# Gated delta-rule attention with post-norm residual and feed-forward block

A Trainium2 kernel in raw Bass, and a series of changes to it. Each change is traced through the code, then its result is given.

`order` builds one list, `steps`, over groups of `GT = 512` tokens, each with four tiles of 128 and eight chunks of 64, and the engine bodies take their own parts of that list. The tensor engine projects a group, forms decay and score blocks and runs the chunk recurrence; its ring steps write three banks in turn, chosen by `ring_use[step] % 3` and counted by `ring_done`. The vector engine builds `nmat`, `amat`, `nv` and `rhs` and inverts the small blocks, which travel through `scratch` by DMA on the sync queue. The scalar engine applies exponentials and activations and copies PSUM results out, and GpSimd prepares masks, gates and scaled states. Buffers are reused across tiles and groups, and counting semaphores, together with the order of each engine's own queue, guard that reuse.

## The inputs

The reference program's inputs, by name, type and shape:

~~~text
L0_attn_x: float32 [1, 2048, 128]
L0_attn_Wq: float32 [128, 1024]
L0_attn_Wk: float32 [128, 1024]
L0_attn_Wv: float32 [128, 256]
L0_attn_Wa: float32 [128, 8]
L0_attn_Wb: float32 [128, 8]
L0_attn_Wg: float32 [128, 256]
L0_attn_Wo: float32 [256, 128]
L0_attn_A_log: float32 [8]
L0_attn_dt_bias: float32 [8]
L0_attn_conv_q: float32 [1024, 4]
L0_attn_conv_k: float32 [1024, 4]
L0_attn_conv_v: float32 [256, 4]
L0_attn_o_norm_w: float32 [32]
L0_ffn_k0: bool [256, 512]
L0_ffn_k1: bool [512, 512]
L0_ffn_k2: bool [512, 128]
L0_ffn_s0: float32 []
L0_ffn_s1: float32 []
L0_ffn_s2: float32 []
~~~

## The kernel

This version passes the check below. Parts that the changes do not touch are left out, as marked.

~~~python
from contextlib import ExitStack
import concourse.bass as bass
from concourse import mybir
F32 = mybir.dt.float32
F16 = mybir.dt.float16
U8 = mybir.dt.uint8
ALU = mybir.AluOpType
ACT = mybir.ActivationFunctionType
AX = mybir.AxisListType
P = 128
C = 64
B = 32
GT = 512
TPG = GT // P
CPG = GT // C
TAPS = 4
EPS = 1e-5
NEG = -1e30
EARLY = 36
LN_EXP = "natural_log_exp_and_others"
LN2 = 0.6931471805599453
def weave(a, b):
    at = sorted([((k + 0.5) / len(a), 0, k) for k in range(len(a))] + [((k + 0.5) / len(b), 1, k) for k in range(len(b))])
    return [(a, b)[which][k] for _, which, k in at]
def order(groups, heads):
    def project(s):
        if s >= groups:
            return []
        out = []
        for i in range(2 * heads):
            out += [("begin", s, i), ("proj", s, i)]
            if i >= 2:
                out.append(("norm2", s, i - 2))
        out += [("norm2", s, i) for i in (2 * heads - 2, 2 * heads - 1)]
        out += [(name, s, i) for i in (2 * heads, 2 * heads + 1) for name in ("begin", "proj")]
        return out + [("gate", s, jj) for jj in range(TPG // 2)]
    def prepare(s):
        if s >= groups:
            return []
        first = [("logs", s, 0)] + [("vals", s, jj) for jj in range(TPG // 2)]
        blocks = []
        for j in range(TPG):
            blocks.append(("decay", s, j))
            for hh in range(2):
                blocks.append(("scores", s, 2 * j + hh))
        blocks.append(("units", s, 0))
        if s > 0:
            blocks = weave(blocks, finish(s - 1, TPG - 1))
        invert = [("invert", s, t) for t in range(1, B)] + [("blocks", s, 0)]
        return first + blocks + weave(invert, project(s + 1)[:EARLY])
    def recur(s, j):
        c = 2 * j
        out = [("keys", s, c), ("keys", s, c + 1), ("read_half", s, c), ("read", s, c)]
        if j == 0:
            out += [("turn", s, 0), ("cross1", s, 0), ("cross2", s, 0)]
        out += [("solve", s, c), ("state_half", s, c), ("state", s, c), ("outs", s, c)]
        if j + 1 < TPG:
            out += [("turn", s, j + 1), ("cross1", s, j + 1)]
        out += [("read_half", s, c + 1), ("read", s, c + 1)]
        if j + 1 < TPG:
            out.append(("cross2", s, j + 1))
        return out + [("solve", s, c + 1), ("state_half", s, c + 1), ("state", s, c + 1), ("outs", s, c + 1)]
    def finish(s, j):
        return [(name, s, j) for name in ("rms", "gated", "turn_o", "mix", "ln1", "split", "up", "mid", "down", "ln2")]
    steps = project(0) + [("cum", 0, 0)] + prepare(0)
    for s in range(groups):
        ahead = project(s + 1)[EARLY:]
        n = -(-len(ahead) // TPG)
        for j in range(TPG):
            part = weave(ahead[j * n:(j + 1) * n], finish(s, j - 1) if j else [])
            steps += weave(recur(s, j), part)
        steps += prepare(s + 1)
    return steps + finish(groups - 1, TPG - 1)
def post_ln_block(nc, x, Wq, Wk, Wv, Wa, Wb, Wg, Wo, A_log, dt_bias, conv_q, conv_k, conv_v, o_norm_w,
                  k0, k1, k2, s0, s1, s2, out):
    T, D = x.shape
    H = A_log.shape[0]
    VD = Wv.shape[1] // H
    HV = H * VD
    F = k1.shape[0]
    assert D == P and Wq.shape[1] == H * P and HV == 2 * P and F == 4 * P and T % GT == 0
    NT = T // P
    NG = T // GT
    NP = 2 * H + 2
    HH = H // 2
    steps = order(NG, H)
    ring_use = {}
    for st in steps:
        name, s, i = st
        if name in ("logs", "gate", "vals", "decay", "scores", "cross1", "cross2", "keys", "turn_o", "mix", "split", "up", "mid", "down"):
            ring_use[st] = len(ring_use)
    ring_steps = list(ring_use)
    with ExitStack() as ctx:
        def sb(name, shape, dt=F32):
            return ctx.enter_context(nc.sbuf_tensor(name, shape, dt))
        def sem(name):
            return ctx.enter_context(nc.semaphore(name))
        bank = [ctx.enter_context(nc.psum_tensor(f"bank{i}", [P, 512], F32)) for i in range(8)]
# ... lines 99 to 185 left out
        scratch = nc.dram_tensor("scratch", (2, 2, P, B * B), F32, kind="Internal").ap()
# ... lines 187 to 226 left out
        NCONST = 12
        N_SMALL, N_W, N_MLP = 9, 3, 3
        def tile_heads(ap, tile):
            return ap[:, tile * H:(tile + 1) * H]
        def keys_of(buf, h):
            return buf[:, h, :, C:3 * C]
        def queries_of(buf, h):
            return buf[:, h, :, :].rearrange("p n (a t) -> p n a t", a=4)[:, :, 0:4:3, :]
        def over(ap, n):
            return ap.unsqueeze(len(ap.shape)).to_broadcast(list(ap.shape) + [n])
        def heads(ap):
            return ap.rearrange("p (h v) -> p h v", v=VD)
        def wait_ring(eng, step):
            eng.wait_ge(ring_done, ring_use[step] + 1)
            return ring_bank[ring_use[step] % 3]
        def bank_read(step):
# ... lines 243 to 252 left out
        def _(sp):
# ... lines 254 to 278 left out
            def to_units(s, j):
                sp.wait_ge(scores_done, 2 * (TPG * s + j) + 2)
                for b in range(4):
                    u = (4 * j + b) * H
                    sp.dma_start(scratch[0, s % 2, u:u + H, :].rearrange("h (i t) -> i h t", t=B),
                                 nmat[b * B:(b + 1) * B, j, :, b % 2 * B:(b % 2 + 1) * B]).then_inc(unit_out, 16)
            for name, s, i in steps:
                if name == "scores" and i % 2:
                    to_units(s, i // 2)
                elif name == "units":
                    sp.wait_ge(unit_out, 16 * 4 * TPG * (s + 1))
                    if s == 0:
                        sp.wait_ge(mlpw_done, 2)
# ... lines 292 to 295 left out
                elif name == "blocks":
                    sp.wait_ge(inv_step, 63 * (s + 1))
                    for j in range(TPG):
                        us = slice(4 * H * j, 4 * H * (j + 1))
                        sp.dma_start(scratch[1, s % 2, us], unit[us, :, :].rearrange("p i t -> p (i t)")
                                     ).then_inc(block_out[j], 16)
                    if s >= 1:
                        sp.wait_ge(solve_done, CPG * s)
                    sp.wait_ge(zero_done, 1)
                    for j in range(TPG):
# ... lines 306 to 320 left out
            for i in range(2):
                sp.wait_ge(stored[i], 16 * NT // 2)
            sp.wait_ge(unit_out, 16 * 4 * TPG * NG)
            for j in range(TPG):
                sp.wait_ge(block_out[j], 16 * NG)
        @block.gpsimd
        def _(pool):
            n_done = [0]
            def then_next(ins):
                n_done[0] += 1
                ins.then_inc(pool_done, 1)
                pool.wait_ge(pool_done, n_done[0])
# ... lines 333 to 365 left out
            nc.gpsimd.memset(umat[:, :, :, :], 0.0).then_inc(zero_done, 1)
            def mlp_weights(part):
                if part == 0:
                    pool.wait_ge(ld_mlp, 16 * N_MLP)
# ... lines 370 to 383 left out
                elif part < 7:
                    ks = slice(2 * (part - 5), 2 * (part - 4))
                    pool.wait_ge(mlpw_step, part - 2)
                    nc.gpsimd.tensor_scalar(w1[:, ks, :], w1[:, ks, :], s_work[:, 3:4], None, ALU.mult
                                            ).then_inc(mlpw_done, 1)
            def squares(s, i):
# ... lines 390 to 395 left out
                elif s > 0:
                    pool.wait_ge(ring_done, ring_use[("vals", s - 1, 1)] + 1)
                if w == 0:
                    src, dst = keys_of(kq[s % 2], m), sq[:, w, :].rearrange("p (n t) -> p n t", t=P)
                else:
                    src, dst = queries_of(kq[s % 2], m), sq[:, w, :].rearrange("p (n a t) -> p n a t", a=2, t=C)
                nc.gpsimd.tensor_tensor(dst, src, src, ALU.mult).then_inc(sq_done, 1)
            def gates(s, jj):
                pool.wait_ge(gate_act, TPG // 2 * s + jj + 1)
                both = gate[s % 2][:, 2 * jj:2 * jj + 2, :].rearrange("p a (h v) -> p (a h) v", v=VD)
                nc.gpsimd.tensor_tensor(both, both, onw[:, :].unsqueeze(1).to_broadcast([P, 2 * H, VD]), ALU.mult
                                        ).then_inc(gate_done, 1)
            def decay(s, j):
                tile = TPG * s + j
                if tile >= 1:
# ... lines 411 to 422 left out
            def stateg(c):
                if c > 0:
                    pool.wait_ge(state_done, c)
                nc.gpsimd.tensor_tensor(heads(state_g[:, :]), heads(state[:, c % 2, :]),
                                        over(tile_heads(decay_end[:, c % 2], c // 2), VD), ALU.mult
                                        ).then_inc(stateg_done, 1)
# ... lines 429 to 440 left out
        def _(act):
# ... lines 442 to 450 left out
            nc.scalar.activation(lnp, mag, ACT.Ln, bias=1.0).then_inc(lnp_done, 1)
            def cum():
                act.wait_ge(cum_ps, 1)
                nc.scalar.preload_act_table_set(LN_EXP)
                nc.scalar.activation(decay_kq[:, :, :], bank[5][:, P:3 * P].rearrange("p (a n) -> p a n", a=2), ACT.Exp)
                nc.scalar.activation(decay_end[:, :, :], bank[6][:, 0:2 * P].rearrange("p (a n) -> p a n", a=2),
                                     ACT.Exp).then_inc(dg_done, 1)
            def proj(s, i):
# ... lines 459 to 466 left out
                if s >= 2:
                    act.wait_ge(read_done, CPG * (s - 1))
                elif s == 1:
                    act.wait_ge(wtap_done, NP)
                if w == 0:
                    nc.scalar.activation(keys_of(kq[s % 2], m), ps.rearrange("p (n t) -> p n t", t=P), ACT.Silu
                                         ).then_inc(silu_done, 1)
                else:
                    nc.scalar.activation(queries_of(kq[s % 2], m), ps.rearrange("p (n a t) -> p n a t", a=2, t=C),
                                         ACT.Silu).then_inc(silu_done, 1)
            def gates(s, jj):
                ps = wait_ring(act, ("gate", s, jj))
                if s >= 2:
                    act.wait_ge(o_ready, TPG * (s - 1))
                nc.scalar.activation(gate[s % 2][:, 2 * jj:2 * jj + 2, :],
                                                ps[:, :].rearrange("p (a n) -> p a n", a=2), ACT.Silu
                                                ).then_inc(gate_act, 1)
            def logs(s):
                nc.scalar.preload_act_table_set(LN_EXP)
                act.wait_ge(n2_max, s + 1)
                if s >= 1:
                    act.wait_ge(cneg_done, s)
                nc.scalar.activation(lnn[:, :, :], lnn[:, :, :], ACT.Ln).then_inc(log_done, 1)
                act.wait_ge(log_done, s + 1)
                if s >= 1:
                    act.wait_ge(nv_done, TPG // 2 * s)
                if s >= 2:
                    act.wait_ge(rms_step, 3 * TPG * (s - 1))
                nc.scalar.activation(norm_k[:, :], lnn[:, 0, :], ACT.Exp, scale=0.5)
                nc.scalar.activation(inv_q[s % 2][:, :], lnn[:, 1, :], ACT.Exp, scale=-0.5).then_inc(norms_done, 1)
            def decay(s, j):
                tile = TPG * s + j
                act.wait_ge(darg_done, tile + 1)
                nc.scalar.activation(dec[:, tile % 2], dec[:, tile % 2], ACT.Exp).then_inc(dec_done, 1)
                act.wait_ge(dec_done, tile + 1)
                if s >= 1:
                    act.wait_ge(keyd_done, 2 * TPG * s)
                nc.scalar.activation(dend[:, j, :], dec[:, tile % 2, :, C - 1], ACT.Copy).then_inc(dend_done, 1)
            def cross1(s, j):
                tile = TPG * s + j
                ps = wait_ring(act, ("cross1", s, j))
                if tile >= 1:
                    act.wait_ge(ring_done, ring_use[("cross2", (tile - 1) // TPG, (tile - 1) % TPG)] + 1)
                for a in range(2):
                    rows = slice(C * a + B, C * a + C)
                    last = nc.scalar.activation(z21[rows], ps[rows, 0:HV].rearrange("p (h t) -> p h t", t=B), ACT.Copy)
                last.then_inc(z21_done, 1)
            def cross2(s, j):
                ps = wait_ring(act, ("cross2", s, j))
                for a in range(2):
                    rows = slice(C * a, C * a + B)
                    last = nc.scalar.activation(umat[rows, j, :, B:C],
                                                ps[rows, 0:HV].rearrange("p (h t) -> p h t", t=B), ACT.Copy,
                                                scale=-1.0)
                last.then_inc(u12_done, 1)
            def solve(s, i):
                c = CPG * s + i
                rows = slice(C * (c % 2), C * (c % 2) + C)
                act.wait_ge(solve_done, c + 1)
                if c >= 2:
                    act.wait_ge(outs_done, c - 1)
                nc.scalar.activation(sol[rows, :], solve_ps[rows, :], ACT.Copy).then_inc(sol_done, 1)
            def gated(s, j):
                tile = TPG * s + j
                nc.scalar.preload_act_table_set(LN_EXP)
                act.wait_ge(rms_step, 3 * tile + 3)
                nc.scalar.activation(orms[:, :], oss[:, :], ACT.Ln, scale=1.0 / VD, bias=eps[:, 0:1]
                                     ).then_inc(rms_ln, 1)
                act.wait_ge(rms_ln, tile + 1)
                nc.scalar.activation(orms[:, :], orms[:, :], ACT.Exp, scale=-0.5).then_inc(rms_done, 1)
            def turn_o(s, j):
                tile = TPG * s + j
                ps = wait_ring(act, ("turn_o", s, j))
                if tile >= 1:
                    act.wait_ge(ring_done, ring_use[("mix", (tile - 1) // TPG, (tile - 1) % TPG)] + 1)
                nc.scalar.activation(oT[:, :, :], ps[:, 0:HV].rearrange("p (a t) -> p a t", a=2), ACT.Copy
                                     ).then_inc(ot_done, 1)
            def ln1(s, j):
                tile = TPG * s + j
                nc.scalar.preload_act_table_set(LN_EXP)
                act.wait_ge(ln_step, 3 * tile + 3)
                nc.scalar.activation(rstd[:, :], mv[:, 1:2], ACT.Ln, bias=eps[:, 0:1]).then_inc(ln_ln, 1)
                act.wait_ge(ln_ln, tile + 1)
                nc.scalar.activation(rstd[:, :], rstd[:, :], ACT.Exp, scale=-0.5).then_inc(rstd_done, 1)
            def split(s, j):
                tile = TPG * s + j
                ps = wait_ring(act, ("split", s, j))
                if tile >= 1:
                    act.wait_ge(ring_done, ring_use[("up", (tile - 1) // TPG, (tile - 1) % TPG)] + 1)
                nc.scalar.activation(xh[:, 0, :], ps[:, 0:P], ACT.Copy).then_inc(xh_done, 1)
            def up(s, j):
                tile = TPG * s + j
                ps = wait_ring(act, ("up", s, j))
                if tile >= 1:
                    act.wait_ge(ring_done, ring_use[("mid", (tile - 1) // TPG, (tile - 1) % TPG)] + 1)
                nc.scalar.activation(h1[:, 0, :], ps[:, :], ACT.Relu).then_inc(h_hi, 1)
            def mid(s, j):
                tile = TPG * s + j
                ps = wait_ring(act, ("mid", s, j))
                if tile >= 1:
                    act.wait_ge(ring_done, ring_use[("down", (tile - 1) // TPG, (tile - 1) % TPG)] + 1)
                nc.scalar.activation(h2[:, 0, :], ps[:, :], ACT.Relu).then_inc(h_hi, 1)
            def ln2(s, j):
                tile = TPG * s + j
                nc.scalar.preload_act_table_set(LN_EXP)
                act.wait_ge(y_step, 3 * tile + 3)
                nc.scalar.activation(rstd[:, :], mv[:, 1:2], ACT.Ln, bias=eps[:, 0:1]).then_inc(y_ln, 1)
                act.wait_ge(y_ln, tile + 1)
                nc.scalar.activation(rstd[:, :], rstd[:, :], ACT.Exp, scale=-0.5).then_inc(y_rstd, 1)
# ... lines 576 to 586 left out
        def _(dve):
            n_done = [0]
            def then_next(ins):
                n_done[0] += 1
                ins.then_inc(dve_done, 1)
                dve.wait_ge(dve_done, n_done[0])
# ... lines 593 to 611 left out
            for i in range(NP):
                m, w = i // 2, i % 2
                src = wqk_raw[:, w, m * P:(m + 1) * P] if m < H else wv_raw[:, w * P:(w + 1) * P]
                dve.wait_ge(ld_taps[2 * (m // HH) + w if m < H else 4], 16)
                tap = taps_qk[:, w, m * TAPS * P:(m + 1) * TAPS * P] if m < H else taps_v[:, w * TAPS * P:(w + 1) * TAPS * P]
                vec.tensor_tensor(w_taps[:, i, :, :].rearrange("p j c -> p c j"), over(src, TAPS),
                                  tap.rearrange("p (c j) -> p c j", j=TAPS), ALU.mult).then_inc(wtap_done, 1)
            dve.wait_ge(lnp_done, 1)
            pre_ab = pre.rearrange("p (n k) -> p n k", k=2 * H)
            lnp_ab = lnp.rearrange("p (n k) -> p n k", k=2 * H)
            g_v = g[:, :].rearrange("p (n h) -> p n h", h=H)
            lnb_v = lnb[:, :].rearrange("p (n h) -> p n h", h=H)
            then_next(vec.scalar_tensor_tensor(out=g_v, in0=pre_ab[:, :, 0:H], scalar=0.0, in1=lnp_ab[:, :, 0:H],
                                               op0=ALU.max, op1=ALU.add))
            dve.wait_ge(ea_done, 1)
            then_next(vec.scalar_tensor_tensor(out=g_v, in0=g_v, scalar=-1.0,
                                               in1=neg_a[:, :].unsqueeze(1).to_broadcast([P, NT, H]),
                                               op0=ALU.mult, op1=ALU.mult))
            then_next(vec.scalar_tensor_tensor(out=lnb_v, in0=pre_ab[:, :, H:2 * H], scalar=0.0,
                                               in1=lnp_ab[:, :, H:2 * H], op0=ALU.min, op1=ALU.subtract
                                               ))
            vec.tensor_scalar(lnb[:, :], lnb[:, :], LN2, None, ALU.add).then_inc(g_done, 1)
            def cum():
                dve.wait_ge(g_done, 1)
                dve.wait_ge(dg_done, 1)
                vec.tensor_tensor(lnb[:, :], lnb[:, :], bank[5][:, 0:P], ALU.subtract).then_inc(lnb_done, 1)
            def logs(s):
                dve.wait_ge(n2_done, 2 * H * (s + 1))
                if s >= 1:
                    dve.wait_ge(norms_done, s)
                    dve.wait_ge(cneg_done, s)
                vec.tensor_copy(n2_rows, norm_bank[0:2 * H, :]).then_inc(rows_done, 1)
                ps = wait_ring(dve, ("logs", s, 0))
                vec.tensor_scalar(lnn[:, :, :].rearrange("p w (n m) -> p w n m", m=H),
                                  ps[:, 0:2 * TPG * H].rearrange("p (n m w) -> p w n m", m=H, w=2),
                                  1e-12, None, ALU.max).then_inc(n2_max, 1)
                dve.wait_ge(log_done, s + 1)
                if s >= 1:
                    dve.wait_ge(dmask_done, TPG * s)
                dve.wait_ge(lnb_done, 1)
                vec.tensor_tensor(cneg[:, :], lnb[:, TPG * H * s:TPG * H * (s + 1)], lnn[:, 0, :], ALU.subtract
                                  ).then_inc(cneg_done, 1)
            def vals(s, jj):
                ps = wait_ring(dve, ("vals", s, jj))
                dve.wait_ge(norms_done, s + 1)
                if s >= 1:
                    dve.wait_ge(rhs_done, CPG * s)
                vec.tensor_tensor(nv[:, 2 * jj:2 * jj + 2, :].rearrange("p a (h v) -> p (a h) v", v=VD),
                                             ps[:, :].rearrange("p (h v) -> p h v", v=VD),
                                             over(norm_k[:, 2 * H * jj:2 * H * (jj + 1)], VD), ALU.mult
                                             ).then_inc(nv_done, 1)
            def decay(s, j):
                tile = TPG * s + j
                ps = wait_ring(dve, ("decay", s, j))
                dve.wait_ge(dmask_done, tile + 1)
                vec.tensor_tensor(dec[:, tile % 2], ps[:, :].rearrange("p (h t) -> p h t", t=C),
                                             dec[:, tile % 2], ALU.add).then_inc(darg_done, 1)
            def scores(s, i):
                j, hh = i // 2, i % 2
                tile = TPG * s + j
                hs = slice(HH * hh, HH * hh + HH)
                ps = wait_ring(dve, ("scores", s, i))[:, :].rearrange("p (h w t) -> p h w t", w=2, t=C)
                dve.wait_ge(dec_done, tile + 1)
                if s >= 1:
                    dve.wait_ge(unit_out, 16 * 4 * TPG * s)
                    dve.wait_ge(ring_done, ring_use[("cross1", s - 1, TPG - 1)] + 1)
                    dve.wait_ge(outs_done, CPG * s)
                vec.tensor_tensor(nmat[:, j, hs, :], ps[:, :, 0, :], dec[:, tile % 2, hs, :], ALU.mult)
                vec.tensor_tensor(amat[:, j, hs, :], ps[:, :, 1, :], dec[:, tile % 2, hs, :],
                                             ALU.mult).then_inc(scores_done, 1)
            def invert(s, t):
                base = 63 * s
                if t == 1:
                    dve.wait_ge(unit_in, 16 * (s + 1))
                    vec.memset(unit[:, :, :].rearrange("p i t -> p (i t)")[:, 0:B * B:B + 1], 1.0).then_inc(inv_step, 1)
                dve.wait_ge(inv_step, base + 2 * t - 1)
                cut = prod[:, 0:t * t].rearrange("p (r i) -> p r i", i=t)
                vec.tensor_tensor(cut, unit[:, 0:t, 0:t], unit[:, 0:t, t].unsqueeze(1).to_broadcast([P, t, t]),
                                  ALU.mult).then_inc(inv_step, 1)
                dve.wait_ge(inv_step, base + 2 * t)
                vec.tensor_reduce(unit[:, 0:t, t], cut, AX.X, ALU.add, negate=True).then_inc(inv_step, 1)
            def turn(s, j):
                tile = TPG * s + j
                dve.wait_ge(block_in[j], 16 * 4 * (s + 1))
                if tile >= 1:
                    dve.wait_ge(z21_done, tile)
                for a in range(2):
                    rows = slice(C * a, C * a + B)
                    last = vec.transpose(t11[rows], umat[rows, j, :, 0:B])
                last.then_inc(t11_done, 1)
            def keys(s, i):
                j, hh = i // 2, i % 2
                tile = TPG * s + j
                ps = wait_ring(dve, ("keys", s, i))
                dve.wait_ge(dend_done, tile + 1)
                if tile >= 2:
                    dve.wait_ge(state_mm, 2 * (tile - 1))
                vec.tensor_tensor(keyd[:, tile % 2, HH * hh:HH * hh + HH, :],
                                             ps[:, :].rearrange("p (h k) -> p h k", k=P),
                                             over(dend[:, j, HH * hh:HH * hh + HH], P), ALU.mult
                                             ).then_inc(keyd_done, 1)
            def read(s, i):
                c = CPG * s + i
                a, tile = c % 2, c // 2
                rows = slice(C * a, C * a + C)
                dve.wait_ge(read_done, c + 1)
                k_rows = slice(C * (1 - a), C * (2 - a))
                vec.tensor_tensor(heads(gpk[rows, :]), heads(read_ps[k_rows, :]),
                                  over(tile_heads(decay_kq[k_rows, a], tile), VD), ALU.mult).then_inc(gp_step, 1)
                vec.tensor_tensor(heads(gpq[rows, :]), heads(read_ps[rows, :]),
                                  over(tile_heads(decay_kq[rows, a], tile), VD), ALU.mult).then_inc(gp_step, 1)
                dve.wait_ge(gp_step, 2 * c + 1)
                dve.wait_ge(nv_done, TPG // 2 * (s + 1))
                if c >= 2:
                    dve.wait_ge(solve_done, c - 1)
                vec.tensor_tensor(rhs[rows, :], nv[rows, tile % TPG, :], gpk[rows, :], ALU.subtract
                                  ).then_inc(rhs_done, 1)
            def new_state(s, i):
                c = CPG * s + i
                dve.wait_ge(state_mm, c + 1)
                dve.wait_ge(stateg_done, c + 1)
                vec.tensor_tensor(state[:, (c + 1) % 2, :], state_ps, state_g[:, :], ALU.add).then_inc(state_done, 1)
            def outs(s, i):
                c = CPG * s + i
                tile = c // 2
                rows = slice(C * (c % 2), C * (c % 2) + C)
                dve.wait_ge(outs_done, c + 1)
                dve.wait_ge(gp_step, 2 * c + 2)
                if s >= 1:
                    dve.wait_ge(o_ready, tile - TPG + 1)
                    dve.wait_ge(ring_done, ring_use[("turn_o", s - 1, i // 2)] + 1)
                vec.tensor_tensor(o_t[rows, tile % TPG, :], outs_ps[rows, :], gpq[rows, :], ALU.add
                                  ).then_inc(o_done, 1)
            def rms(s, j):
                tile = TPG * s + j
                o = o_t[:, tile % TPG, :]
                dve.wait_ge(o_done, 2 * tile + 2)
# ... lines 749 to 757 left out
            def gated(s, j):
                tile = TPG * s + j
                o = o_t[:, tile % TPG, :]
                dve.wait_ge(gate_done, TPG // 2 * (s + 1))
                then_next(vec.tensor_tensor(o, o, gate[s % 2][:, j, :], ALU.mult))
                dve.wait_ge(rms_done, tile + 1)
                vec.tensor_tensor(heads(o), heads(o), over(orms[:, :], VD), ALU.mult).then_inc(o_ready, 1)
            def layer_stats(src, step_sem, base):
                vec.bn_stats(stats[:, :], src).then_inc(step_sem, 1)
                dve.wait_ge(step_sem, base + 2)
                vec.bn_aggr(mv[:, :], stats[:, :]).then_inc(step_sem, 1)
            def mix(s, j):
                tile = TPG * s + j
                ps = wait_ring(dve, ("mix", s, j))
                dve.wait_ge(xres_in[tile % 2], 16 * (tile // 2 + 1))
                vec.tensor_tensor(x1[:, :], ps[:, 0:P], xres[:, tile % 2, :], ALU.add
                                             ).then_inc(ln_step, 1)
                dve.wait_ge(ln_step, 3 * tile + 1)
                layer_stats(x1[:, :], ln_step, 3 * tile)
            def ln1(s, j):
                tile = TPG * s + j
                dve.wait_ge(ln_step, 3 * tile + 3)
                dve.wait_ge(rstd_done, tile + 1)
                vec.tensor_scalar(xn[:, j % 2, :], x1[:, :], mv[:, 0:1], rstd[:, 0:1], ALU.subtract, ALU.mult
                                  ).then_inc(xn_done, 1)
            def split(s, j):
                tile = TPG * s + j
                ps = wait_ring(dve, ("split", s, j))
                dve.wait_ge(xh_done, tile + 1)
                vec.tensor_tensor(xh[:, 1, :], ps[:, 0:P], xh[:, 0, :], ALU.subtract
                                             ).then_inc(xlo_done, 1)
            def hidden(name, s, j, buf):
                ps = wait_ring(dve, (name, s, j))
                dve.wait_ge(h_hi, 2 * (TPG * s + j) + (2 if name == "mid" else 1))
                vec.scalar_tensor_tensor(out=buf[:, 1, :], in0=ps[:, :], scalar=0.0, in1=buf[:, 0, :],
                                                    op0=ALU.max, op1=ALU.subtract).then_inc(h_lo, 1)
            def down(s, j):
                tile = TPG * s + j
                ps = wait_ring(dve, ("down", s, j))
                vec.scalar_tensor_tensor(out=x3[:, :], in0=ps[:, 0:P], scalar=s_work[:, 5:6],
                                                    in1=xn[:, tile % 2, :], op0=ALU.mult, op1=ALU.add
                                                    ).then_inc(y_step, 1)
                dve.wait_ge(y_step, 3 * tile + 1)
                layer_stats(x3[:, :], y_step, 3 * tile)
            def ln2(s, j):
                tile = TPG * s + j
                dve.wait_ge(y_step, 3 * tile + 3)
                dve.wait_ge(y_rstd, tile + 1)
                if tile >= 2:
                    dve.wait_ge(stored[tile % 2], 16 * (tile // 2))
                vec.tensor_scalar(fin[:, tile % 2, :], x3[:, :], mv[:, 0:1], rstd[:, 0:1], ALU.subtract, ALU.mult
                                  ).then_inc(fin_done, 1)
# ... lines 810 to 823 left out
        def _(pe):
# ... lines 825 to 837 left out
            last.then_inc(z_ps, 1)
            def cum():
                pe.wait_ge(consts, 2)
                pe.wait_ge(g_done, 1)
# ... lines 842 to 848 left out
            def take_ring(step):
                n = ring_use[step]
                if n >= 3:
                    pe.wait_ge(*bank_read(ring_steps[n - 3]))
                elif n == 2:
                    pe.wait_ge(dg_done, 1)
                return ring_bank[n % 3]
            def taps_of(s, i, js):
                for j in js:
                    last = mm(proj_bank[i % 2][:, :], w_taps[:, i, j, :], xT[:, s * GT + j:(s + 1) * GT + j],
                              start=(j == 0), stop=(j == TAPS - 1))
                return last
            def begin(s, i):
                n = NP * s + i
                if n >= 2:
                    pe.wait_ge(silu_done, n - 1)
                if s == 0:
                    pe.wait_ge(wtap_done, i + 1)
                taps_of(s, i, range(TAPS // 2))
            def proj(s, i):
                taps_of(s, i, range(TAPS // 2, TAPS)).then_inc(proj_done, 1)
            def norm2(s, i):
                n = 2 * H * s + i
                if i == 0 and s > 0:
                    pe.wait_ge(rows_done, s)
                pe.wait_ge(sq_done, n + 1)
                mm(norm_bank[0:2 * H, :], pick[:, 2 * H - 1 - i:4 * H - 1 - i], sq[:, i % 2, :],
                   start=(i == 0), stop=(i == 2 * H - 1)).then_inc(n2_done, 1)
            def logs(s, _):
                ps = take_ring(("logs", s, 0))
                pe.wait_ge(rows_done, s + 1)
                for j in range(TPG):
                    last = nc.tensor.transpose(ps[:, j * 2 * H:(j + 1) * 2 * H], n2_rows[:, j * P:(j + 1) * P],
                                               ident[0:2 * H, 0:2 * H])
                last.then_inc(ring_done, 1)
            def gates(s, jj):
                ps = take_ring(("gate", s, jj))
                for a in range(2):
                    t0 = TAPS - 1 + s * GT + (2 * jj + a) * P
                    last = mm(ps[:, a * HV:(a + 1) * HV], xT[:, t0:t0 + P], wg[:, :], start=True, stop=True)
                last.then_inc(ring_done, 1)
            def vals(s, jj):
                ps = take_ring(("vals", s, jj))
                pe.wait_ge(silu_done, NP * (s + 1))
                for a in range(2):
                    for w in range(2):
                        last = nc.tensor.transpose(ps[:, a * HV + w * P:a * HV + (w + 1) * P],
                                                   vT[:, w, (2 * jj + a) * P:(2 * jj + a + 1) * P], ident[:, :])
                last.then_inc(ring_done, 1)
            def decay(s, j):
                ps = take_ring(("decay", s, j))
                pe.wait_ge(gtri_done, TPG * s + j + 1)
                mm(ps[:, :], same_chunk[:, :], g_tri[:, :, :].rearrange("p h t -> p (h t)"), start=True, stop=True
                   ).then_inc(ring_done, 1)
            def scores(s, i):
                j, hh = i // 2, i % 2
                ps = take_ring(("scores", s, i))
                for h in range(HH):
                    for a in range(2):
# ... lines 908 to 912 left out
                        last = mm(dst[:, C:2 * C], k_cols, q_cols, start=True, stop=True)
                last.then_inc(ring_done, 1)
            def cross1(s, j):
                ps = take_ring(("cross1", s, j))
                pe.wait_ge(t11_done, TPG * s + j + 1)
                for a in range(2):
                    src, dst = slice(C * a, C * a + B), slice(C * a + B, C * a + C)
                    for h in range(H):
                        last = mm(ps[dst, h * B:(h + 1) * B], nmat[src, j, h, B:C], t11[src, h, :],
                                  start=True, stop=True)
                last.then_inc(ring_done, 1)
            def cross2(s, j):
                ps = take_ring(("cross2", s, j))
                pe.wait_ge(z21_done, TPG * s + j + 1)
                for a in range(2):
                    src, dst = slice(C * a + B, C * a + C), slice(C * a, C * a + B)
                    for h in range(H):
                        last = mm(ps[dst, h * B:(h + 1) * B], z21[src, h, :], umat[src, j, h, B:C],
                                  start=True, stop=True)
                last.then_inc(ring_done, 1)
            def keys(s, i):
                j, hh = i // 2, i % 2
                ps = take_ring(("keys", s, i))
                for h in range(HH):
                    last = nc.tensor.transpose(ps[:, h * P:(h + 1) * P],
                                               kq[s % 2][:, HH * hh + h, j, C:3 * C], ident[:, :])
                last.then_inc(ring_done, 1)
            def read_heads(s, i, hs):
                c = CPG * s + i
                for h in hs:
                    last = mm(read_ps[:, h * VD:(h + 1) * VD], kq[s % 2][:, h, i // 2, i % 2 * P:(i % 2 + 1) * P],
                              state[:, c % 2, h * VD:(h + 1) * VD], start=True, stop=True)
                return last
            def read_half(s, i):
                c = CPG * s + i
                if c > 0:
                    pe.wait_ge(state_done, c)
                read_heads(s, i, range(HH))
            def read(s, i):
                read_heads(s, i, range(HH, H)).then_inc(read_done, 1)
# ... lines 953 to 963 left out
            def state_heads(s, i, hs):
                c = CPG * s + i
                rows = slice(C * (c % 2), C * (c % 2) + C)
                for h in hs:
                    last = mm(state_ps[:, h * VD:(h + 1) * VD], keyd[rows, c // 2 % 2, h, :],
                              sol[rows, h * VD:(h + 1) * VD], start=True, stop=True)
                return last
            def state_half(s, i):
                c = CPG * s + i
                pe.wait_ge(sol_done, c + 1)
                pe.wait_ge(gp_step, 2 * c + 2)
                pe.wait_ge(keyd_done, 2 * (c // 2) + 2)
                state_heads(s, i, range(HH))
            def new_state(s, i):
                state_heads(s, i, range(HH, H)).then_inc(state_mm, 1)
            def outs(s, i):
                c = CPG * s + i
                rows = slice(C * (c % 2), C * (c % 2) + C)
                for h in range(H):
                    last = mm(outs_ps[rows, h * VD:(h + 1) * VD], amat[rows, i // 2, h, :],
                              sol[rows, h * VD:(h + 1) * VD], start=True, stop=True)
                last.then_inc(outs_done, 1)
            def turn_o(s, j):
                tile = TPG * s + j
                ps = take_ring(("turn_o", s, j))
                pe.wait_ge(o_ready, tile + 1)
                for w in range(2):
                    last = nc.tensor.transpose(ps[:, w * P:(w + 1) * P], o_t[:, tile % TPG, w * P:(w + 1) * P], ident[:, :])
                last.then_inc(ring_done, 1)
            def mix(s, j):
                tile = TPG * s + j
                ps = take_ring(("mix", s, j))
                pe.wait_ge(ot_done, tile + 1)
                for w in range(2):
                    last = mm(ps[:, 0:P], oT[:, w, :], wo[:, w, :], start=(w == 0), stop=(w == 1))
                last.then_inc(ring_done, 1)
            def split(s, j):
                ps = take_ring(("split", s, j))
                pe.wait_ge(xn_done, TPG * s + j + 1)
                nc.tensor.transpose(ps[:, 0:P], xn[:, j % 2, :], ident[:, :]).then_inc(ring_done, 1)
            def up(s, j):
                ps = take_ring(("up", s, j))
                pe.wait_ge(xlo_done, TPG * s + j + 1)
                pe.wait_ge(mlpw_done, 2)
                for f in range(4):
                    cols = slice(f * P, (f + 1) * P)
                    for part in range(2):
                        last = mm(ps[:, cols], w0[:, cols], xh[:, part, :], start=(part == 0), stop=(part == 1))
                last.then_inc(ring_done, 1)
            def mid(s, j):
                ps = take_ring(("mid", s, j))
                pe.wait_ge(h_lo, 2 * (TPG * s + j) + 1)
                for f in range(4):
                    cols = slice(f * P, (f + 1) * P)
                    for k in range(4):
                        for part in range(2):
                            last = mm(ps[:, cols], w1[:, k, cols], h1[:, part, k * P:(k + 1) * P],
                                      start=(k == 0 and part == 0), stop=(k == 3 and part == 1))
                last.then_inc(ring_done, 1)
            def down(s, j):
                ps = take_ring(("down", s, j))
                pe.wait_ge(h_lo, 2 * (TPG * s + j) + 2)
                for k in range(4):
                    for part in range(2):
                        last = mm(ps[:, 0:P], h2[:, part, k * P:(k + 1) * P], w2[:, k, :],
                                  start=(k == 0 and part == 0), stop=(k == 3 and part == 1))
                last.then_inc(ring_done, 1)
            do = {"begin": begin, "proj": proj, "norm2": norm2, "logs": logs, "gate": gates, "vals": vals, "decay": decay, "scores": scores,
                  "cross1": cross1, "cross2": cross2, "keys": keys, "read_half": read_half, "read": read, "solve": solve,
# ... lines 1033 to 1038 left out
_NAMES = ("L0_attn_x L0_attn_Wq L0_attn_Wk L0_attn_Wv L0_attn_Wa L0_attn_Wb L0_attn_Wg L0_attn_Wo L0_attn_A_log "
          "L0_attn_dt_bias L0_attn_conv_q L0_attn_conv_k L0_attn_conv_v L0_attn_o_norm_w L0_ffn_k0 L0_ffn_k1 "
          "L0_ffn_k2 L0_ffn_s0 L0_ffn_s1 L0_ffn_s2").split()
def kernel(**inputs):
# ... lines 1043 to 1047 left out
    for name in _NAMES:
# ... lines 1049 to 1054 left out
        args.append(nc.dram_tensor(f"in_{name}", a.shape, mybir.dt.from_np(a.dtype), kind="ExternalInput").ap())
    T, D = arrays["in_L0_attn_x"].shape
    args.append(nc.dram_tensor("out", (T, D), F32, kind="ExternalOutput").ap())
# ... lines 1058 to 1061 left out
~~~

## The check

Each version is built for the chip and then run in the instruction-level simulator with its race detector on. The run must end, and the outputs must be finite and agree with the reference within bounds. A version can fail by a data race (a PSUM bank conflict among them), a semaphore race, a deadlock, NaN or inf, wrong values, a read of memory that it has not written, or a refusal by the build. The simulator fills memory that was never written with NaN and refuses most reads of bytes that still belong to an earlier tile.

## Change 1, to the kernel above

~~~diff
--- before.py
+++ after.py
@@ -16,7 +16,6 @@
 TAPS = 4
 EPS = 1e-5
 NEG = -1e30
-EARLY = 36
 LN_EXP = "natural_log_exp_and_others"
 LN2 = 0.6931471805599453
 def weave(a, b):
@@ -34,20 +33,14 @@
         out += [("norm2", s, i) for i in (2 * heads - 2, 2 * heads - 1)]
         out += [(name, s, i) for i in (2 * heads, 2 * heads + 1) for name in ("begin", "proj")]
         return out + [("gate", s, jj) for jj in range(TPG // 2)]
-    def prepare(s):
+    def front(s, j):
         if s >= groups:
             return []
-        first = [("logs", s, 0)] + [("vals", s, jj) for jj in range(TPG // 2)]
-        blocks = []
-        for j in range(TPG):
-            blocks.append(("decay", s, j))
-            for hh in range(2):
-                blocks.append(("scores", s, 2 * j + hh))
-        blocks.append(("units", s, 0))
-        if s > 0:
-            blocks = weave(blocks, finish(s - 1, TPG - 1))
+        out = [("decay", s, j), ("scores", s, 2 * j), ("scores", s, 2 * j + 1)]
+        return out + ([("vals", s, j // 2)] if j % 2 else [])
+    def inverses(s):
         invert = [("invert", s, t) for t in range(1, B)] + [("blocks", s, 0)]
-        return first + blocks + weave(invert, project(s + 1)[:EARLY])
+        return [("units", s, 0)] + weave(invert, (finish(s - 1, TPG - 1) if s else []) + project(s + 1))
     def recur(s, j):
         c = 2 * j
         out = [("keys", s, c), ("keys", s, c + 1), ("read_half", s, c), ("read", s, c)]
@@ -62,14 +55,17 @@
         return out + [("solve", s, c + 1), ("state_half", s, c + 1), ("state", s, c + 1), ("outs", s, c + 1)]
     def finish(s, j):
         return [(name, s, j) for name in ("rms", "gated", "turn_o", "mix", "ln1", "split", "up", "mid", "down", "ln2")]
-    steps = project(0) + [("cum", 0, 0)] + prepare(0)
+    steps = project(0) + [("cum", 0, 0), ("logs", 0, 0)]
+    for j in range(TPG):
+        steps += front(0, j)
     for s in range(groups):
-        ahead = project(s + 1)[EARLY:]
-        n = -(-len(ahead) // TPG)
+        steps += inverses(s)
+        if s + 1 < groups:
+            steps.append(("logs", s + 1, 0))
         for j in range(TPG):
-            part = weave(ahead[j * n:(j + 1) * n], finish(s, j - 1) if j else [])
+            part = weave(front(s + 1, j - 1), finish(s, j - 1)) if j else []
             steps += weave(recur(s, j), part)
-        steps += prepare(s + 1)
+        steps += front(s + 1, TPG - 1)
     return steps + finish(groups - 1, TPG - 1)
 def post_ln_block(nc, x, Wq, Wk, Wv, Wa, Wb, Wg, Wo, A_log, dt_bias, conv_q, conv_k, conv_v, o_norm_w,
                   k0, k1, k2, s0, s1, s2, out):
@@ -500,7 +496,7 @@
                 nc.scalar.activation(dec[:, tile % 2], dec[:, tile % 2], ACT.Exp).then_inc(dec_done, 1)
                 act.wait_ge(dec_done, tile + 1)
                 if s >= 1:
-                    act.wait_ge(keyd_done, 2 * TPG * s)
+                    act.wait_ge(keyd_done, 2 * TPG * (s - 1) + 2 * j + 2)
                 nc.scalar.activation(dend[:, j, :], dec[:, tile % 2, :, C - 1], ACT.Copy).then_inc(dend_done, 1)
             def cross1(s, j):
                 tile = TPG * s + j
@@ -640,6 +636,8 @@
                 if s >= 1:
                     dve.wait_ge(norms_done, s)
                     dve.wait_ge(cneg_done, s)
+                if s >= 1:
+                    dve.wait_ge(inv_step, 63 * s)
                 vec.tensor_copy(n2_rows, norm_bank[0:2 * H, :]).then_inc(rows_done, 1)
                 ps = wait_ring(dve, ("logs", s, 0))
                 vec.tensor_scalar(lnn[:, :, :].rearrange("p w (n m) -> p w n m", m=H),
@@ -673,9 +671,10 @@
                 ps = wait_ring(dve, ("scores", s, i))[:, :].rearrange("p (h w t) -> p h w t", w=2, t=C)
                 dve.wait_ge(dec_done, tile + 1)
                 if s >= 1:
-                    dve.wait_ge(unit_out, 16 * 4 * TPG * s)
-                    dve.wait_ge(ring_done, ring_use[("cross1", s - 1, TPG - 1)] + 1)
-                    dve.wait_ge(outs_done, CPG * s)
+                    if i == 0:
+                        dve.wait_ge(unit_out, 16 * 4 * TPG * s)
+                    dve.wait_ge(ring_done, ring_use[("cross1", s - 1, j)] + 1)
+                    dve.wait_ge(outs_done, CPG * (s - 1) + 2 * j + 2)
                 vec.tensor_tensor(nmat[:, j, hs, :], ps[:, :, 0, :], dec[:, tile % 2, hs, :], ALU.mult)
                 vec.tensor_tensor(amat[:, j, hs, :], ps[:, :, 1, :], dec[:, tile % 2, hs, :],
                                              ALU.mult).then_inc(scores_done, 1)
@@ -721,7 +720,7 @@
                 vec.tensor_tensor(heads(gpq[rows, :]), heads(read_ps[rows, :]),
                                   over(tile_heads(decay_kq[rows, a], tile), VD), ALU.mult).then_inc(gp_step, 1)
                 dve.wait_ge(gp_step, 2 * c + 1)
-                dve.wait_ge(nv_done, TPG // 2 * (s + 1))
+                dve.wait_ge(nv_done, TPG // 2 * s + i // 4 + 1)
                 if c >= 2:
                     dve.wait_ge(solve_done, c - 1)
                 vec.tensor_tensor(rhs[rows, :], nv[rows, tile % TPG, :], gpk[rows, :], ALU.subtract
~~~

The change moves decay, scores, vals and logs of the next group into or ahead of the current group's recurrence, and narrows several waits to one tile. Two things are to be checked: whether the rhs_done count awaited in vals is reached by read steps ahead of it in the vector engine's order, and whether the waits in scores cover every earlier reader of nmat and amat.

`vals(s, jj)` rewrites `nv` behind `dve.wait_ge(rhs_done, CPG * s)`, which is 8 for group 1. Only `read` increments `rhs_done`, once per chunk, on the vector engine itself. `front(1, 1)` carries `("vals", 1, 0)`, and the new `order` weaves it into `recur(0, 2)`. Counted from 0, the second read there is entry 11 of 17, position 0.68. `vals` is entry 12 of the 14 in `part`, position 0.89, so it comes after that read.

When the vector engine reaches the wait it has passed the reads of chunks 0 to 5, and `rhs_done` can stand at 6 only. The reads of chunks 6 and 7 lie in `recur(0, 3)`, behind the wait on the same in-order queue. The two missing increments need instructions that the wait itself holds back.

In `scores`, the count 256·s at `i == 0` covers the DMA reads of `nmat`, the `cross1` count covers its matmul reads at tile j, and `outs_done` at 8(s−1)+2j+2 covers both `amat` reads. Nothing is open there, but the vector engine never passes `vals(1, 0)`: the kernel deadlocks.

Verdict: it deadlocks.

Result: the version deadlocked.

~~~text
DeadlockException: Deadlock detected!
simulate(): machine quiescent with 27 timeline(s) still parked — deadlock:
  Core 0: DVE waits for an instruction of its own.
  Core 0: DVE is stuck at I-2248 (TensorTensor, kernel.py:657): rhs_done (Sem167) is 6 an
~~~

## Change 2, to the kernel above

~~~diff
--- before.py
+++ after.py
@@ -673,9 +673,10 @@
                 ps = wait_ring(dve, ("scores", s, i))[:, :].rearrange("p (h w t) -> p h w t", w=2, t=C)
                 dve.wait_ge(dec_done, tile + 1)
                 if s >= 1:
-                    dve.wait_ge(unit_out, 16 * 4 * TPG * s)
-                    dve.wait_ge(ring_done, ring_use[("cross1", s - 1, TPG - 1)] + 1)
-                    dve.wait_ge(outs_done, CPG * s)
+                    if i == 0:
+                        dve.wait_ge(unit_out, 16 * 4 * TPG * s)
+                    dve.wait_ge(ring_done, ring_use[("cross1", s - 1, j)] + 1)
+                    dve.wait_ge(outs_done, CPG * (s - 1) + 2 * j + 2)
                 vec.tensor_tensor(nmat[:, j, hs, :], ps[:, :, 0, :], dec[:, tile % 2, hs, :], ALU.mult)
                 vec.tensor_tensor(amat[:, j, hs, :], ps[:, :, 1, :], dec[:, tile % 2, hs, :],
                                              ALU.mult).then_inc(scores_done, 1)
~~~

The change makes scores wait for unit_out only at i == 0 and for ring_done and outs_done counts of its own tile instead of the whole previous group. Two things are to be checked: whether the unit_out wait at i == 0 covers the DMA reads of nmat for every later i, and whether the per-tile counts cover all engine reads of nmat and amat at tile j.

`to_units` reads `nmat` with four DMAs per tile, each adding 16 to `unit_out`, so the earlier groups give 16·4·4·s = 256·s. A DMA of group s cannot fill that count: it first needs `scores_done` at 8s+2, and before `scores(s, 0)` writes there are only 8s. `prepare` lists the scores of a group as i = 0 to 7 on one vector queue, so the wait at `i == 0` stands in front of every later write. All DMA reads are finished for all eight steps.

On the tensor engine `cross1(s - 1, j)` reads `nmat[src, j, h, B:C]`, and its last matmul increments `ring_done`. The Trainium skill's PSUM page says matmuls complete in program order, so `ring_use[("cross1", s - 1, j)] + 1` includes that step. `outs` reads `amat[rows, i // 2, h, :]` and adds one per chunk. Tile j has chunks 2j and 2j+1, so 8(s−1)+2j+2 includes both. Steps 2j and 2j+1 write only tile j, half the heads each, and both make these waits. No read at tile j can meet its rewrite.

Verdict: it passes the check.

Result: the version passed the check.

## Change 3, to the kernel above

~~~diff
--- before.py
+++ after.py
@@ -721,7 +721,7 @@
                 vec.tensor_tensor(heads(gpq[rows, :]), heads(read_ps[rows, :]),
                                   over(tile_heads(decay_kq[rows, a], tile), VD), ALU.mult).then_inc(gp_step, 1)
                 dve.wait_ge(gp_step, 2 * c + 1)
-                dve.wait_ge(nv_done, TPG // 2 * (s + 1))
+                dve.wait_ge(nv_done, TPG // 2 * s + i // 4 + 1)
                 if c >= 2:
                     dve.wait_ge(solve_done, c - 1)
                 vec.tensor_tensor(rhs[rows, :], nv[rows, tile % TPG, :], gpk[rows, :], ALU.subtract
~~~

The change lowers the nv_done count that read waits for, from all vals steps of the group to those up to the one indexed by i // 4. Two things are to be checked: whether that count covers the vals step that writes the nv tile read for chunk i, and whether every other access to nv and rhs is ordered by waits apart from the one lowered.

`read(s, i)` takes `nv[rows, tile % TPG, :]`, and `tile % TPG` equals i // 2. `vals(s, jj)` writes tiles 2jj and 2jj+1, so the writer of that tile is `vals(s, i // 4)`. Two vals steps per group, jj = 0 then 1, are the only increments of `nv_done`, and the Trainium skill's PSUM page states that the vector queue is strict FIFO. After `vals(s, 0)` the count is 2s+1, which i = 0 to 3 await; after `vals(s, 1)` it is 2s+2, which i = 4 to 7 await as they did before. The four earlier reads touch tiles 0 and 1 only, so the count covers their writer.

Rewriting `nv` still needs `dve.wait_ge(rhs_done, CPG * s)`, all 8s reads of earlier groups. The scalar engine replaces `norm_k`, an input of `vals`, only behind its own `nv_done` wait in `logs`. `rhs` uses rows by c % 2, so its previous user is chunk c−2, and `dve.wait_ge(solve_done, c - 1)` is that chunk's count. `gpk` is awaited by `gp_step` at 2c+1. None of these depends on the lowered count.

Verdict: it passes the check.

Result: the version passed the check.

## Change 4, to the kernel above

~~~diff
--- before.py
+++ after.py
@@ -500,7 +500,7 @@
                 nc.scalar.activation(dec[:, tile % 2], dec[:, tile % 2], ACT.Exp).then_inc(dec_done, 1)
                 act.wait_ge(dec_done, tile + 1)
                 if s >= 1:
-                    act.wait_ge(keyd_done, 2 * TPG * s)
+                    act.wait_ge(keyd_done, 2 * TPG * (s - 1) + 2 * j + 2)
                 nc.scalar.activation(dend[:, j, :], dec[:, tile % 2, :, C - 1], ACT.Copy).then_inc(dend_done, 1)
             def cross1(s, j):
                 tile = TPG * s + j
~~~

The change lowers the keyd_done count that the scalar engine's decay awaits before writing dend, from the whole previous group to its tiles up to j. Two things are to be checked: whether the reuse of dec and keyd is ordered by waits other than the lowered one, and whether the new count covers both keys steps that read dend at tile j.

`keyd_done` is incremented by `keys`, which reads a ring bank and `dend` and writes `keyd`; it does not touch `dec`. For `dec`, `darg_done` at tile+1 puts the vector add in front of the scalar `Exp`, and `dec_done` at tile+1 puts the `Exp` in front of the `dend` copy and of `scores`. All of these waits remain. `keyd` has two slots by tile % 2. Before a rewrite, `dve.wait_ge(state_mm, 2 * (tile - 1))` demands both state steps of tile−2, which are its readers. The lowered wait ordered neither buffer's reuse.

The copy writes `dend[:, j, :]` alone. Its readers in group s−1 are `keys` with i = 2j and i = 2j+1, one half of the heads each, with one increment each. The Trainium skill's PSUM page calls the vector queue strict FIFO, and `recur` lists the keys by rising tile, so 8(s−1)+2j+2 is reached only when both are done: 2 for s = 1, j = 0, and 8 for j = 3. Keys of tiles beyond j read other slices of `dend`, so the copy need not wait for them. Every read of the overwritten slice stays ahead of the write.

Verdict: it passes the check.

Result: the version passed the check.
